# A change to a kernel

A Trainium2 kernel in Tile for eight cores. Each change is traced through the code before it is run; then its result is given, and at the end why.

## The inputs

From the reference program:

~~~python
kernel_name = 'mk_prb_d1_jaxref_r4_e43d69'
_drawn_inputs = setup_float32
def setup_float32(seed: int=0):
    np.random.seed(seed)
    _w = jnp.asarray
    def _L0_attn_setup():
        import jax, jax.numpy as jnp
        import numpy as np
        import math
        D_MODEL = 256
        NUM_HEADS = 16
        D_HEAD = D_MODEL // NUM_HEADS
        N_FREQ = D_HEAD // 2 + 1
        COMPRESSION_RATIO = 0.5
        def _spectral_filter(t, mask):
            tf = jnp.fft.rfft(t, axis=-1)
            tf = tf * mask
            return jnp.fft.irfft(tf, n=t.shape[-1], axis=-1).astype(t.dtype)
        key = jax.random.key(0)
        k_x, k_qkv, k_out, k_b, k_m = jax.random.split(key, 5)
        B, S = (2, 512)
        x = jax.random.normal(k_x, (B, S, D_MODEL), dtype=jnp.float32)
        w_qkv = jax.random.normal(k_qkv, (D_MODEL, 3 * D_MODEL), dtype=jnp.float32) / math.sqrt(D_MODEL)
        w_out = jax.random.normal(k_out, (D_MODEL, D_MODEL), dtype=jnp.float32) / math.sqrt(D_MODEL)
        b_out = jax.random.normal(k_b, (D_MODEL,), dtype=jnp.float32) * 0.01
        init_logit = math.log(COMPRESSION_RATIO / (1.0 - COMPRESSION_RATIO))
        mask_logits = init_logit + 0.1 * jax.random.normal(k_m, (N_FREQ,), dtype=jnp.float32)
        return {'x': x, 'w_qkv': w_qkv, 'w_out': w_out, 'b_out': b_out, 'mask_logits': mask_logits}
    _L0_attn_in = _L0_attn_setup()
    def _L0_ffn_setup():
        import jax, jax.numpy as jnp
        import numpy as np
        import math
        BETA = 0.9
        THRESHOLD = 1.0
        NUM_STEPS = 5
        ALPHA = 2.0
        @jax.custom_vjp
        def spike_fn(u):
            return (u > 0).astype(u.dtype)
        def _spike_fwd(u):
            return (spike_fn(u), u)
        def _spike_bwd(u, g):
            s = jnp.pi / 2.0 * ALPHA * u
            return (g * (ALPHA / 2.0) / (1.0 + s * s),)
        spike_fn.defvjp(_spike_fwd, _spike_bwd)
        key = jax.random.key(0)
        k1, k2, k3 = jax.random.split(key, 3)
        n_embd = 256
        x = jax.random.normal(k1, (4, 512, n_embd), dtype=jnp.float32)
        W_fc = jax.random.normal(k2, (4 * n_embd, n_embd), dtype=jnp.float32) / math.sqrt(n_embd)
        W_proj = jax.random.normal(k3, (n_embd, 4 * n_embd), dtype=jnp.float32) / math.sqrt(4 * n_embd)
        return {'x': x, 'W_fc': W_fc, 'W_proj': W_proj}
    _L0_ffn_in = _L0_ffn_setup()
    _d = {'L0_attn_x': _L0_attn_in['x'], 'L0_attn_w_qkv': _L0_attn_in['w_qkv'], 'L0_attn_w_out': _L0_attn_in['w_out'], 'L0_attn_b_out': _L0_attn_in['b_out'], 'L0_attn_mask_logits': _L0_attn_in['mask_logits'], 'L0_ffn_W_fc': _L0_ffn_in['W_fc'], 'L0_ffn_W_proj': _L0_ffn_in['W_proj']}
    _x0 = _d['L0_attn_x']
    _d['L0_attn_x'] = jax.random.normal(jax.random.fold_in(jax.random.key(0), 1), (2, 2048, 256), dtype=_x0.dtype)
    del _x0
    return _d
def setup_float32(seed=0):
    import zlib
    import numpy as np
    out = dict(_drawn_inputs(seed))
    spreads = {}
    factors = {'L0_attn_b_out': 7.009, 'L0_attn_mask_logits': 35.705}
    for name, (base, spread) in spreads.items():
        noise = np.random.default_rng([zlib.crc32(name.encode()), seed]).standard_normal(out[name].shape)
        drawn = base * np.exp(spread * noise) if base else spread * noise
        out[name] = jnp.asarray(drawn.astype(out[name].dtype))
    for name, factor in factors.items():
        out[name] = (out[name] * factor).astype(out[name].dtype)
    return out
def setup_inputs():
    return {k: jnp.asarray(v).astype(jnp.bfloat16) for k, v in setup_float32(0).items()}
~~~

## The kernel

This version passes the check below.

~~~python
import math
from contextlib import ExitStack
import ml_dtypes
import numpy as np
import concourse.bass as bass
import concourse.tile as tile
from concourse import mybir
from concourse.kernels.custom_comms.operand import DstId, remote_transfer
from concourse.libnrt import (
    PhysicalAddress,
    get_dma_mask_from_physical,
    logical_to_physical_core_id,
)
BF = mybir.dt.bfloat16
F32 = mybir.dt.float32
I16 = mybir.dt.int16
ALU = mybir.AluOpType
ACTF = mybir.ActivationFunctionType
ET = mybir.EngineType
P = 128
SC = 128.0 / math.log(2.0)
BIAS3 = math.log(3.0) + 0.0011
ONES2 = float(np.array([0x3F803F80], np.uint32).view(np.float32)[0])
GROUPS = [list(range(8))]
def input_shard_spec():
    return {"L0_attn_x": ("core_a", ("core_b", "hbm"), None)}
def _consts():
    k = np.arange(P)
    ident = np.eye(P, dtype=np.float32)
    sel = np.zeros((P, P), np.float32)
    for m in range(P):
        sel[(m // 32) * 32 + 16 + m % 16, m] = 1.0
    blk = (k[:, None] // 16 == k[None, :] // 16)
    even = ((k // 16) % 2 == 0)[None, :]
    cbf = np.concatenate([ident, sel, blk & even, blk & ~even], 1).astype(np.float32)
    f = np.arange(9)[:, None]
    ang = 2 * np.pi * f * (k % 16)[None, :] / 16
    w = np.full((9, 1), 2.0)
    w[0] = w[8] = 1.0
    gw = w / 64.0 * SC
    cs = np.concatenate([np.cos(ang), np.sin(ang), np.cos(ang) * gw, np.sin(ang) * gw], 1).astype(np.float32)
    return cbf, cs
def _phys(arm, logical):
    return logical_to_physical_core_id(logical, arm.node_id_4, trn_type="TRN2")
def _pick(ps, pd, n, taken):
    free = get_dma_mask_from_physical(ps, pd) & ~taken
    got = [e for e in range(16) if free >> e & 1][:n]
    assert len(got) == n
    return sum(1 << e for e in got)
def kernel(tc, ins, outs):
    nc = tc.nc
    out = outs[0]
    x = ins["L0_attn_x"]
    cbf_np, cs_np = _consts()
    with ExitStack() as es:
        cp = es.enter_context(tc.sbuf_pool(name="const", bufs=1))
        sp = es.enter_context(tc.sbuf_pool(name="work", bufs=2))
        pp = es.enter_context(tc.sbuf_pool(name="probs", bufs=24))
        ps = es.enter_context(tc.psum_pool(name="ps", bufs=3))
        pv = es.enter_context(tc.psum_pool(name="pv", bufs=2))
        es.enter_context(tc.manual_schedule(engines={ET.PE, ET.Activation, ET.DVE, ET.SP}))
        def S():
            return ps.tile([P, 2, 512], F32, name="s")
        def SB():
            return ps.tile([P, 2, 1024], BF, name="s")
        clk = {"A": 0.0, "D": 0.0}
        def evac(dst, src, cols, eng=None):
            ca, cd = clk["A"] + 50 + 0.833 * cols, clk["D"] + 65 + 1.04 * cols
            if eng == "A" or (eng is None and ca <= cd):
                clk["A"] = ca
                nc.scalar.copy(dst, src)
            else:
                clk["D"] = cd
                nc.vector.tensor_copy(dst, src)
        x_sb = cp.tile([P, 4, 256], BF, name="x_sb")
        xv = x[0].rearrange("(p t) d -> p t d", p=P)
        ml = cp.tile([9, 1], BF, name="ml")
        wqkv = cp.tile([P, 2, 768], BF, name="wqkv")
        cbf = cp.tile([P, 512], BF, name="cbf")
        cs = cp.tile([9, 512], F32, name="cs")
        wfc = cp.tile([P, 8, 256], BF, name="wfc")
        wpr = cp.tile([P, 2, 1024], BF, name="wpr")
        b_sb = cp.tile([P, 256], BF, name="b_sb")
        wo = cp.tile([P, 4, 256], BF, name="wo")
        nc.sync.dma_start(out=x_sb[:, 0:2], in_=xv[:, 0:2])
        nc.scalar.dma_start(out=wqkv[:], in_=ins["L0_attn_w_qkv"].rearrange("(k p) n -> p k n", p=P))
        nc.sync.dma_start(out=ml[:], in_=ins["L0_attn_mask_logits"].rearrange("(p o) -> p o", o=1))
        nc.scalar.preload_act_table_set("natural_log_exp_and_others")
        nc.sync.dma_start(out=cs[:], in_=nc.inline_tensor(cs_np, name="c_cs")[:])
        nc.sync.dma_start(out=cbf[:], in_=nc.inline_tensor(cbf_np.astype(ml_dtypes.bfloat16), name="c_bf")[:])
        nc.sync.dma_start(out=x_sb[:, 2:4], in_=xv[:, 2:4])
        nc.sync.dma_start(out=wfc[:], in_=ins["L0_ffn_W_fc"].rearrange("(f p) d -> p f d", p=P))
        nc.sync.dma_start(out=wpr[:], in_=ins["L0_ffn_W_proj"].rearrange("(k p) f -> p k f", p=P))
        ident = cbf[:, 0:P]
        sel = cbf[:, P : 2 * P]
        every = cp.tile([P, 8, 4, 256], BF, name="every")
        vaug = cp.tile([P, 4, 4, 16, 32], BF, name="vaug")
        nc.gpsimd.memset(every[:].rearrange("p a b c -> p (a b c)").bitcast(F32), 0.0)
        def vaug_ones(s):
            nc.gpsimd.memset(vaug[:, s].rearrange("p t h i -> p (t h i)").bitcast(F32)
                             .rearrange("p (a i) -> p a i", i=16)[:, :, 8:16], ONES2)
        vaug_ones(0)
        st = cp.tile([P, 4, 6], F32, name="st")
        mv = cp.tile([P, 4, 2], F32, name="mv")
        lnv = cp.tile([P, 4], F32, name="lnv")
        rstd = cp.tile([P, 4], F32, name="rstd")
        xn = cp.tile([P, 4, 256], BF, name="xn")
        xnT = cp.tile([P, 2, 512], BF, name="xnT")
        def stats(h):
            for t in (2 * h, 2 * h + 1):
                nc.vector.bn_stats(st[:, t, :], x_sb[:, t, :])
            for t in (2 * h, 2 * h + 1):
                nc.vector.bn_aggr(mv[:, t, :], st[:, t, :])
        eps = cp.tile([P, 1], F32, name="eps")
        nc.vector.memset(eps[:], 1e-5)
        def rs(h):
            sl = slice(2 * h, 2 * h + 2)
            nc.scalar.activation(lnv[:, sl], mv[:, sl, 1], ACTF.Ln, bias=eps[:, 0:1])
            nc.scalar.activation(rstd[:, sl], lnv[:, sl], ACTF.Exp, scale=-0.5)
        def norm(h):
            for t in (2 * h, 2 * h + 1):
                nc.vector.tensor_scalar(xn[:, t, :], x_sb[:, t, :], mv[:, t, 0:1], rstd[:, t : t + 1], ALU.subtract, ALU.mult)
        nl = cp.tile([9, 1], F32, name="nl")
        m2 = cp.tile([9, 1], F32, name="m2")
        acs = cp.tile([9, 2 * P], F32, name="acs")
        bd = cp.tile([P, 2, P], BF, name="bd")
        wqT = cp.tile([P, 4, P], BF, name="wqT")
        wq2 = cp.tile([P, 2, 512], BF, name="wq2")
        nc.vector.tensor_scalar(nl[:], ml[:], -1.0, 44.0, ALU.mult, ALU.min)
        nc.scalar.activation(m2[:], nl[:], ACTF.Exp)
        nc.scalar.activation(m2[:], m2[:], ACTF.Ln, bias=1.0)
        nc.scalar.activation(m2[:], m2[:], ACTF.Exp, scale=-2.0)
        stats(0)
        nc.vector.tensor_scalar(acs[:], cs[:, 2 * P : 4 * P], m2[:, 0:1], None, ALU.mult)
        rs(0)
        norm(0)
        wqT_ps = pv.tile([P, 1024], BF, name="acc")
        for hf in range(2):
            for kd in range(2):
                nc.tensor.transpose(wqT_ps[:, (hf * 2 + kd) * P : (hf * 2 + kd + 1) * P],
                                    wqkv[:, kd, hf * P : (hf + 1) * P], ident)
        nc.scalar.copy(wqT[:].rearrange("p a b -> p (a b)"), wqT_ps[:, 0:512])
        bd_ps = pv.tile([P, 512], F32, name="acc")
        for j in range(2):
            nc.tensor.matmul(bd_ps[:, 0:P], lhsT=acs[:, j * P : (j + 1) * P], rhs=cs[:, j * P : (j + 1) * P],
                             start=j == 0, stop=j == 1)
        for par in range(2):
            nc.vector.tensor_tensor(bd[:, par, :], bd_ps[:, 0:P], cbf[:, (2 + par) * P : (3 + par) * P], ALU.mult)
        def wq2_half(hf):
            w_ps = S()
            for kd in range(2):
                nc.tensor.matmul(w_ps[:, 0, kd * 256 : (kd + 1) * 256], lhsT=wqT[:, hf * 2 + kd, :],
                                 rhs=bd[:].rearrange("p a b -> p (a b)"), start=True, stop=True)
            evac(wq2[:, :, hf * 256 : (hf + 1) * 256], w_ps[:, 0, :].rearrange("p (k n) -> p k n", k=2), 512)
        def xT(h):
            x_ps = SB()
            for kd in range(2):
                for t in range(2):
                    nc.tensor.transpose(x_ps[:, 0, kd * 256 + t * P : kd * 256 + (t + 1) * P],
                                        xn[:, 2 * h + t, kd * P : (kd + 1) * P], ident)
            for kd in range(2):
                evac(xnT[:, kd, h * 256 : (h + 1) * 256], x_ps[:, 0, kd * 256 : (kd + 1) * 256], 256, "DA"[kd] if h == 0 else "D")
        kv = cp.tile([P, 4, 2048], BF, name="kv")
        qT = cp.tile([P, 4, 512], BF, name="qT")
        def kproj(hf, lo, n, eng=None):
            k_ps = S()
            for kd in range(2):
                nc.tensor.matmul(k_ps[:, 0, 0:n], lhsT=wqkv[:, kd, 256 + hf * P : 256 + (hf + 1) * P],
                                 rhs=xnT[:, kd, lo : lo + n], start=kd == 0, stop=kd == 1)
            evac(kv[:, 0, hf * 512 + lo : hf * 512 + lo + n], k_ps[:, 0, 0:n], n, eng)
        def qproj(qds, h, eng=None):
            q_ps = S()
            for i, qd in enumerate(qds):
                for kd in range(2):
                    nc.tensor.matmul(q_ps[:, i // 2, (i % 2) * 256 : (i % 2 + 1) * 256], lhsT=wq2[:, kd, qd * P : (qd + 1) * P],
                                     rhs=xnT[:, kd, h * 256 : (h + 1) * 256], start=kd == 0, stop=kd == 1)
            n = len(qds)
            evac(qT[:, qds[0] : qds[0] + n, h * 256 : (h + 1) * 256],
                 q_ps[:].rearrange("p a (b c) -> p (a b) c", b=2)[:, 0:n, :], n * 256, eng)
        def vproj():
            v_ps = S()
            for t in range(4):
                for kd in range(2):
                    nc.tensor.matmul(v_ps[:, t // 2, (t % 2) * 256 : (t % 2) * 256 + 256],
                                     lhsT=xnT[:, kd, t * P : (t + 1) * P], rhs=wqkv[:, kd, 512:768],
                                     start=kd == 0, stop=kd == 1)
            evac(kv[:, 0, 1024:2048], v_ps[:].rearrange("p a b -> p (a b)"), 1024, "D")
        def vaug_fill(s):
            nc.gpsimd.tensor_copy(
                vaug[:, s, :, :, 0:16],
                kv[:, s, 1024:2048].rearrange("p (t h i) -> p t h i", t=4, h=16))
        probs = {}
        def scores(u):
            h, qd, s, tp = u
            hf = qd // 2
            for a in range(2):
                sc = S()
                for k in range(2):
                    t = 2 * tp + k
                    for b in range(2):
                        g = 2 * a + b
                        nc.tensor.matmul(sc[:, b, k * 256 : (k + 1) * 256],
                                         lhsT=kv[32 * g : 32 * g + 32, s, hf * 512 + t * P : hf * 512 + (t + 1) * P],
                                         rhs=qT[32 * g : 32 * g + 32, qd, h * 256 : (h + 1) * 256],
                                         start=True, stop=True, tile_position=(32 * g, 0))
                if clk["D"] + 2403 < clk["A"] + 904:
                    clk["D"] += 2403
                    tt = pp.tile([P, 2, 512], BF, name="T", bufs=3)
                    ee = pp.tile([P, 2, 512], BF, name="E", bufs=6)
                    mm = pp.tile([P, 2, 512], BF, name="M", bufs=6)
                    nc.vector.tensor_scalar(tt[:].bitcast(I16), sc[:], 16384.0, 0.0, ALU.add, ALU.max)
                    nc.vector.tensor_scalar(ee[:].bitcast(I16), tt[:].bitcast(I16), 0x7F80, None, ALU.bitwise_and)
                    nc.vector.tensor_scalar(mm[:].bitcast(I16), tt[:].bitcast(I16), 0x7F, 0x3F00, ALU.bitwise_and, ALU.bitwise_or)
                    nc.vector.tensor_tensor(mm[:], tt[:], mm[:], ALU.mult)
                    probs[u, a] = [ee, mm]
                else:
                    clk["A"] += 904
                    pt = pp.tile([P, 2, 512], BF, name="pt", bufs=14)
                    nc.scalar.activation(pt[:], sc[:], ACTF.Exp, bias=BIAS3, scale=1.0 / SC)
                    probs[u, a] = [pt]
        acc = {}
        npv = {}
        def pvmm(u):
            h, qd, s, tp = u
            key = (h, qd // 2)
            if key not in acc:
                acc[key] = pv.tile([P, 2, 256], F32, name="acc")
            npv.setdefault(key, 0)
            first, last = npv[key] == 0, npv[key] == 15
            ops = []
            for k in range(2):
                for n in range(2):
                    for g in range(4):
                        lst = probs[u, g // 2]
                        if n < len(lst):
                            ops.append((g, 2 * tp + k, lst[n][:, g % 2, k * 256 : (k + 1) * 256]))
            seen = [0] * 4
            total = [sum(1 for o in ops if o[0] == g) for g in range(4)]
            for g, t, rhs in ops:
                hd = (qd // 2) * 8 + 2 * g + qd % 2
                nc.tensor.matmul(acc[key][32 * g : 32 * g + 32, qd % 2, :], lhsT=vaug[:, s, t, hd, :], rhs=rhs,
                                 start=first and seen[g] == 0, stop=last and seen[g] == total[g] - 1,
                                 tile_position=(0, 32 * g))
                seen[g] += 1
            npv[key] += 1
        onorm = cp.tile([P, 4, 512], BF, name="onorm")
        def finish(h, hf, final):
            o = sp.tile([P, 512], BF, name="o")
            evac(o[:], acc[h, hf][:].rearrange("p a b -> p (a b)"), 512, "D" if final else None)
            d_ps = S()
            nc.tensor.matmul(d_ps[:, 0, :], lhsT=sel, rhs=o[:], start=True, stop=True)
            r = sp.tile([P, 512], F32, name="r")
            nc.scalar.activation(r[:], d_ps[:, 0, :], ACTF.Ln)
            nc.scalar.activation(r[:], r[:], ACTF.Exp, scale=-1.0)
            clk["A"] += 1000
            eng = nc.vector if final else nc.gpsimd
            eng.tensor_tensor(onorm[:, 2 * hf : 2 * hf + 2, h * 256 : (h + 1) * 256],
                              o[:].rearrange("p (a b) -> p a b", a=2), r[:].rearrange("p (a b) -> p a b", a=2), ALU.mult)
        base = cp.tile([P, 4, 256], F32, name="base")
        wfcT = cp.tile([P, 2, 1024], BF, name="wfcT")
        wprT = cp.tile([P, 8, 256], BF, name="wprT")
        hT = cp.tile([P, 8, 512], BF, name="hT")
        def f_wfc(kd):
            tp = SB()
            for f in range(8):
                nc.tensor.transpose(tp[:, 0, f * P : (f + 1) * P], wfc[:, f, kd * P : (kd + 1) * P], ident)
            evac(wfcT[:, kd, :], tp[:, 0, :], 1024)
        def f_wpr(kd):
            tp = SB()
            for f in range(8):
                nc.tensor.transpose(tp[:, 0, f * P : (f + 1) * P], wpr[:, kd, f * P : (f + 1) * P], ident)
            evac(wprT[:, :, kd * P : (kd + 1) * P], tp[:, 0, :].rearrange("p (f b) -> p f b", f=8), 1024)
        def f_h(f2):
            hp = S()
            for b in range(2):
                f = 2 * f2 + b
                for kd in range(2):
                    nc.tensor.matmul(hp[:, b, :], lhsT=wfcT[:, kd, f * P : (f + 1) * P], rhs=xnT[:, kd, :],
                                     start=kd == 0, stop=kd == 1)
            hr = sp.tile([P, 2, 512], F32, name="hr")
            nc.scalar.activation(hr[:], hp[:], ACTF.Relu)
            clk["A"] += 904
            nc.gpsimd.tensor_tensor(hT[:, 2 * f2 : 2 * f2 + 2, :], hr[:], hr[:], ALU.mult)
        y = cp.tile([P, 1024], F32, name="y")
        def f_y():
            yp = S()
            for t in range(4):
                for f in range(8):
                    nc.tensor.matmul(yp[:, t // 2, (t % 2) * 256 : (t % 2) * 256 + 256], lhsT=hT[:, f, t * P : (t + 1) * P],
                                     rhs=wprT[:, f, :], start=f == 0, stop=f == 7)
            evac(y[:], yp[:].rearrange("p a b -> p (a b)"), 1024)
        def f_scan():
            cnt = cp.tile([P, 1024], F32, name="cnt")
            mem = cp.tile([P, 1024], F32, name="mem")
            spk = cp.tile([P, 1024], F32, name="spk")
            nc.gpsimd.tensor_copy(mem[:], y[:])
            for n in range(5):
                nc.gpsimd.tensor_scalar(spk[:], mem[:], 1.0, None, ALU.is_gt)
                if n == 0:
                    nc.gpsimd.tensor_copy(cnt[:], spk[:])
                else:
                    nc.gpsimd.tensor_tensor(cnt[:], cnt[:], spk[:], ALU.add)
                if n < 4:
                    nc.gpsimd.tensor_scalar(mem[:], mem[:], 0.9, None, ALU.mult)
                    nc.gpsimd.tensor_tensor(mem[:], mem[:], y[:], ALU.add)
                    nc.gpsimd.tensor_tensor(mem[:], mem[:], spk[:], ALU.subtract)
            nc.gpsimd.tensor_scalar(cnt[:], cnt[:], 0.2, None, ALU.mult)
            bfl = base[:].rearrange("p a b -> p (a b)")
            nc.gpsimd.tensor_tensor(bfl, cnt[:], x_sb[:].rearrange("p a b -> p (a b)"), ALU.add)
            for t in range(4):
                nc.gpsimd.tensor_tensor(base[:, t, :], base[:, t, :], b_sb[:], ALU.add)
        def late_loads():
            nc.sync.dma_start(out=b_sb[:], in_=ins["L0_attn_b_out"].rearrange("(o d) -> o d", o=1).broadcast_to([P, 256]))
            wov = ins["L0_attn_w_out"].rearrange("(hf j par i) d -> j i hf par d", hf=2, j=4, par=2, i=16)
            for j in range(4):
                for hf in range(2):
                    nc.sync.dma_start(out=wo[32 * j : 32 * j + 16, 2 * hf : 2 * hf + 2, :], in_=wov[j, :, hf])
        mine = cp.tile([P, 4, 256], BF, name="mine")
        opt = {}
        def oproj(h, hf):
            if h not in opt:
                opt[h] = S()
            for t in range(2):
                for qd in (2 * hf, 2 * hf + 1):
                    nc.tensor.matmul(opt[h][:, 0, t * 256 : (t + 1) * 256],
                                     lhsT=onorm[:, qd, (2 * h + t) * P : (2 * h + t + 1) * P],
                                     rhs=wo[:, qd, :], start=qd == 0 and t == 0, stop=qd == 3 and t == 1)
        def omine(h):
            nc.vector.tensor_tensor(mine[:, 2 * h : 2 * h + 2, :].rearrange("p a b -> p (a b)"), opt[h][:, 0, :],
                                    base[:, 2 * h : 2 * h + 2, :].rearrange("p a b -> p (a b)"), ALU.add)
            clk["D"] += 600
        def send(h):
            sl = slice(2 * h, 2 * h + 2)
            for arm in tc.SwitchCoreId([ET.Pool], n=512):
                me = arm.logical
                r0 = me - me % 8
                if me % 8 == 0:
                    cc.wait_inc(cc.sems[1 + h], 8 * 7, acquire=[every[:, 1:8, sl]])
                else:
                    pa = PhysicalAddress.from_phys(_phys(arm, r0))
                    m = _pick(arm.pa.phys, pa.phys, 8, 0)
                    cc.remote_dma_fused([remote_transfer(
                        dst_ids=[DstId(rid=pa.rid, pnc=pa.pnc)], dma_engine_mask=m,
                        remote_sem=cc.sems[1 + h].sem, src=mine[:, sl], dst=every[:, me % 8, sl])])
        ov = out.rearrange("b (c p t) d -> (b c) p t d", c=4, p=P)
        def store(h):
            sl = slice(2 * h, 2 * h + 2)
            nc.sync.dma_start(out=ov[0, :, sl], in_=mine[:, sl])
            nc.sync.dma_start(out=ov[1:8, :, sl].rearrange("r p t d -> p r t d"), in_=every[:, 1:8, sl])
        cc = None
        def exchange():
            nonlocal cc
            cc = es.enter_context(tc.collective(replica_groups=GROUPS, shared_outs=[kv[:], every[:]], sems=3))
            for arm in tc.SwitchCoreId([ET.Pool], n=512):
                me = arm.logical
                taken, transfers = 0, []
                for d in range(1, 4):
                    peer = me - me % 4 + (me % 4 + d) % 4
                    pa = PhysicalAddress.from_phys(_phys(arm, peer))
                    m = _pick(arm.pa.phys, pa.phys, 5, taken)
                    taken |= m
                    transfers.append(remote_transfer(
                        dst_ids=[DstId(rid=pa.rid, pnc=pa.pnc)], dma_engine_mask=m,
                        remote_sem=cc.sems[0].sem, src=kv[:, 0, :], dst=kv[:, d, :]))
                cc.remote_dma_fused(transfers)
            cc.wait_inc(cc.sems[0], 15, acquire=[kv[:, d, :] for d in range(1, 4)])
            vaug_fill(0)
            for s in range(1, 4):
                vaug_ones(s)
            for s in range(1, 4):
                vaug_fill(s)
            nc.gpsimd.memset(wo[:], 0.0)
            late_loads()
        units = [(0, qd, 0, tp) for qd in range(4) for tp in range(2)]
        units += [(0, qd, s, tp) for qd in range(4) for s in range(1, 4) for tp in range(2)]
        units += [(1, qd, s, tp) for qd in range(4) for s in range(4) for tp in range(2)]
        fill = {
            0: [lambda: stats(1), lambda: rs(1), lambda: norm(1), lambda: xT(1), lambda: kproj(0, 256, 256, "D")],
            1: [lambda: qproj([1], 0, "D")],
            2: [lambda: vproj()],
            3: [lambda: kproj(1, 0, 512, "D"), lambda: exchange(), lambda: wq2_half(1), lambda: qproj([2, 3], 0)],
            9: [lambda: f_wfc(0)], 10: [lambda: f_wfc(1)], 11: [lambda: f_wpr(0)], 12: [lambda: f_wpr(1)],
            13: [lambda: f_h(0)], 14: [lambda: f_h(1)], 15: [lambda: f_h(2)], 16: [lambda: f_h(3)],
            19: [lambda: f_y(), lambda: f_scan()],
            22: [lambda: qproj([0, 1, 2, 3], 1)],
            40: [lambda: oproj(0, 0), lambda: oproj(0, 1), lambda: omine(0), lambda: send(0), lambda: store(0)],
        }
        wq2_half(0)
        xT(0)
        kproj(0, 0, 256, "D")
        qproj([0], 0, "A")
        clk["A"], clk["D"] = 0.0, 0.0
        LAG = 3
        pend = []
        def drain_one(final=False):
            e = pend.pop(0)
            pvmm(e)
            key = (e[0], e[1] // 2)
            if npv[key] == 16:
                finish(*key, final)
        for i, u in enumerate(units):
            scores(u)
            pend.append(u)
            for fn in fill.get(i, []):
                fn()
            while len(pend) > LAG and i >= 4:
                drain_one()
        oproj(1, 0)
        while pend:
            drain_one(len(pend) == 1)
        oproj(1, 1)
        omine(1)
        send(1)
        store(1)
~~~

## The check

Each version is built for the chip and then run in the instruction-level simulator with its race detector on. The run must end, and the outputs must be finite and agree with the reference within bounds. A version can fail by a data race, a semaphore race, a deadlock, NaN or inf, wrong values, a read of memory that it has not written, or a refusal by the build. The simulator fills memory that was never written with NaN and refuses most reads of bytes that still belong to an earlier tile. Tile gives a tile its slot at its first write; tiles of one tag take their slots in the order in which the code first writes them, while other ready work may be reordered; a deadlock over slots is found when the kernel is built.

## Change 1, to the kernel above

~~~diff
--- before.py
+++ after.py
@@ -82,17 +82,27 @@
         wpr = cp.tile([P, 2, 1024], BF, name="wpr")
         b_sb = cp.tile([P, 256], BF, name="b_sb")
         wo = cp.tile([P, 4, 256], BF, name="wo")
+        wqv = ins["L0_attn_w_qkv"].rearrange("(k p) n -> p k n", p=P)
         nc.sync.dma_start(out=x_sb[:, 0:2], in_=xv[:, 0:2])
-        nc.scalar.dma_start(out=wqkv[:], in_=ins["L0_attn_w_qkv"].rearrange("(k p) n -> p k n", p=P))
-        nc.sync.dma_start(out=ml[:], in_=ins["L0_attn_mask_logits"].rearrange("(p o) -> p o", o=1))
+        nc.scalar.dma_start(out=ml[:], in_=ins["L0_attn_mask_logits"].rearrange("(p o) -> p o", o=1))
         nc.scalar.preload_act_table_set("natural_log_exp_and_others")
+        nc.sync.dma_start(out=cbf[:], in_=nc.inline_tensor(cbf_np.astype(ml_dtypes.bfloat16), name="c_bf")[:])
+        nc.sync.dma_start(out=wqkv[:, :, 0:256], in_=wqv[:, :, 0:256])
         nc.sync.dma_start(out=cs[:], in_=nc.inline_tensor(cs_np, name="c_cs")[:])
-        nc.sync.dma_start(out=cbf[:], in_=nc.inline_tensor(cbf_np.astype(ml_dtypes.bfloat16), name="c_bf")[:])
+        nc.sync.dma_start(out=wqkv[:, :, 256:768], in_=wqv[:, :, 256:768])
         nc.sync.dma_start(out=x_sb[:, 2:4], in_=xv[:, 2:4])
         nc.sync.dma_start(out=wfc[:], in_=ins["L0_ffn_W_fc"].rearrange("(f p) d -> p f d", p=P))
         nc.sync.dma_start(out=wpr[:], in_=ins["L0_ffn_W_proj"].rearrange("(k p) f -> p k f", p=P))
+        nc.sync.dma_start(out=b_sb[:], in_=ins["L0_attn_b_out"].rearrange("(o d) -> o d", o=1).broadcast_to([P, 256]))
         ident = cbf[:, 0:P]
         sel = cbf[:, P : 2 * P]
+        warm = cp.tile([P, 512], BF, name="warm")
+        nc.vector.memset(warm[:], 0.0)
+        warm_ps = S()
+        def warmup(n):
+            for _ in range(n):
+                nc.tensor.matmul(warm_ps[:, 0, :], lhsT=warm[:, 0:P], rhs=warm[:], start=True, stop=True)
+        warmup(11)
         every = cp.tile([P, 8, 4, 256], BF, name="every")
         vaug = cp.tile([P, 4, 4, 16, 32], BF, name="vaug")
         nc.gpsimd.memset(every[:].rearrange("p a b c -> p (a b c)").bitcast(F32), 0.0)
@@ -126,11 +136,11 @@
         bd = cp.tile([P, 2, P], BF, name="bd")
         wqT = cp.tile([P, 4, P], BF, name="wqT")
         wq2 = cp.tile([P, 2, 512], BF, name="wq2")
+        stats(0)
         nc.vector.tensor_scalar(nl[:], ml[:], -1.0, 44.0, ALU.mult, ALU.min)
         nc.scalar.activation(m2[:], nl[:], ACTF.Exp)
         nc.scalar.activation(m2[:], m2[:], ACTF.Ln, bias=1.0)
         nc.scalar.activation(m2[:], m2[:], ACTF.Exp, scale=-2.0)
-        stats(0)
         nc.vector.tensor_scalar(acs[:], cs[:, 2 * P : 4 * P], m2[:, 0:1], None, ALU.mult)
         rs(0)
         norm(0)
@@ -281,36 +291,37 @@
             nc.scalar.activation(hr[:], hp[:], ACTF.Relu)
             clk["A"] += 904
             nc.gpsimd.tensor_tensor(hT[:, 2 * f2 : 2 * f2 + 2, :], hr[:], hr[:], ALU.mult)
-        y = cp.tile([P, 1024], F32, name="y")
+        y = cp.tile([P, 4, 256], F32, name="y")
         def f_y():
             yp = S()
             for t in range(4):
                 for f in range(8):
                     nc.tensor.matmul(yp[:, t // 2, (t % 2) * 256 : (t % 2) * 256 + 256], lhsT=hT[:, f, t * P : (t + 1) * P],
                                      rhs=wprT[:, f, :], start=f == 0, stop=f == 7)
-            evac(y[:], yp[:].rearrange("p a b -> p (a b)"), 1024)
-        def f_scan():
-            cnt = cp.tile([P, 1024], F32, name="cnt")
-            mem = cp.tile([P, 1024], F32, name="mem")
-            spk = cp.tile([P, 1024], F32, name="spk")
-            nc.gpsimd.tensor_copy(mem[:], y[:])
-            for n in range(5):
-                nc.gpsimd.tensor_scalar(spk[:], mem[:], 1.0, None, ALU.is_gt)
-                if n == 0:
-                    nc.gpsimd.tensor_copy(cnt[:], spk[:])
-                else:
-                    nc.gpsimd.tensor_tensor(cnt[:], cnt[:], spk[:], ALU.add)
-                if n < 4:
-                    nc.gpsimd.tensor_scalar(mem[:], mem[:], 0.9, None, ALU.mult)
-                    nc.gpsimd.tensor_tensor(mem[:], mem[:], y[:], ALU.add)
-                    nc.gpsimd.tensor_tensor(mem[:], mem[:], spk[:], ALU.subtract)
-            nc.gpsimd.tensor_scalar(cnt[:], cnt[:], 0.2, None, ALU.mult)
-            bfl = base[:].rearrange("p a b -> p (a b)")
-            nc.gpsimd.tensor_tensor(bfl, cnt[:], x_sb[:].rearrange("p a b -> p (a b)"), ALU.add)
+            evac(y[:].rearrange("p a b -> p (a b)"), yp[:].rearrange("p a b -> p (a b)"), 1024)
+        xb = cp.tile([P, 4, 256], F32, name="xb")
+        cnt = cp.tile([P, 4, 256], F32, name="cnt")
+        mem = cp.tile([P, 4, 256], F32, name="mem")
+        tmp = cp.tile([P, 4, 256], F32, name="tmp")
+        def f_xb():
             for t in range(4):
-                nc.gpsimd.tensor_tensor(base[:, t, :], base[:, t, :], b_sb[:], ALU.add)
+                nc.gpsimd.tensor_tensor(xb[:, t, :], x_sb[:, t, :], b_sb[:], ALU.add)
+        def f_scan(h):
+            def F(tl):
+                return tl[:, 2 * h : 2 * h + 2, :].rearrange("p a b -> p (a b)")
+            c, m, a, yh = F(cnt), F(mem), F(tmp), F(y)
+            G = nc.gpsimd
+            G.tensor_scalar(c, yh, 1.0, None, ALU.is_gt)
+            G.scalar_tensor_tensor(a, yh, 0.9, yh, ALU.mult, ALU.add)
+            G.tensor_tensor(m, c, a, ALU.subtract)
+            for n in range(4):
+                if n < 3:
+                    G.scalar_tensor_tensor(a, m, 0.9, yh, ALU.mult, ALU.subtract)
+                G.scalar_tensor_tensor(c, m, -1.0, c, ALU.is_lt, ALU.add)
+                if n < 3:
+                    G.scalar_tensor_tensor(m, m, -1.0, a, ALU.is_lt, ALU.add)
+            G.scalar_tensor_tensor(F(base), c, 0.2, F(xb), ALU.mult, ALU.add)
         def late_loads():
-            nc.sync.dma_start(out=b_sb[:], in_=ins["L0_attn_b_out"].rearrange("(o d) -> o d", o=1).broadcast_to([P, 256]))
             wov = ins["L0_attn_w_out"].rearrange("(hf j par i) d -> j i hf par d", hf=2, j=4, par=2, i=16)
             for j in range(4):
                 for hf in range(2):
@@ -335,13 +346,13 @@
                 me = arm.logical
                 r0 = me - me % 8
                 if me % 8 == 0:
-                    cc.wait_inc(cc.sems[1 + h], 8 * 7, acquire=[every[:, 1:8, sl]])
+                    cc.wait_inc(cc.sems[3 + h], 8 * 7, acquire=[every[:, 1:8, sl]])
                 else:
                     pa = PhysicalAddress.from_phys(_phys(arm, r0))
                     m = _pick(arm.pa.phys, pa.phys, 8, 0)
                     cc.remote_dma_fused([remote_transfer(
                         dst_ids=[DstId(rid=pa.rid, pnc=pa.pnc)], dma_engine_mask=m,
-                        remote_sem=cc.sems[1 + h].sem, src=mine[:, sl], dst=every[:, me % 8, sl])])
+                        remote_sem=cc.sems[3 + h].sem, src=mine[:, sl], dst=every[:, me % 8, sl])])
         ov = out.rearrange("b (c p t) d -> (b c) p t d", c=4, p=P)
         def store(h):
             sl = slice(2 * h, 2 * h + 2)
@@ -350,45 +361,46 @@
         cc = None
         def exchange():
             nonlocal cc
-            cc = es.enter_context(tc.collective(replica_groups=GROUPS, shared_outs=[kv[:], every[:]], sems=3))
+            cc = es.enter_context(tc.collective(replica_groups=GROUPS, shared_outs=[kv[:], every[:]], sems=5))
             for arm in tc.SwitchCoreId([ET.Pool], n=512):
                 me = arm.logical
-                taken, transfers = 0, []
                 for d in range(1, 4):
                     peer = me - me % 4 + (me % 4 + d) % 4
                     pa = PhysicalAddress.from_phys(_phys(arm, peer))
-                    m = _pick(arm.pa.phys, pa.phys, 5, taken)
-                    taken |= m
-                    transfers.append(remote_transfer(
+                    m = _pick(arm.pa.phys, pa.phys, 16, 0)
+                    cc.remote_dma_fused([remote_transfer(
                         dst_ids=[DstId(rid=pa.rid, pnc=pa.pnc)], dma_engine_mask=m,
-                        remote_sem=cc.sems[0].sem, src=kv[:, 0, :], dst=kv[:, d, :]))
-                cc.remote_dma_fused(transfers)
-            cc.wait_inc(cc.sems[0], 15, acquire=[kv[:, d, :] for d in range(1, 4)])
+                        remote_sem=cc.sems[d - 1].sem, src=kv[:, 0, :], dst=kv[:, d, :])])
             vaug_fill(0)
             for s in range(1, 4):
                 vaug_ones(s)
+            nc.gpsimd.memset(wo[:].rearrange("p a b -> p (a b)").bitcast(F32), 0.0)
+            late_loads()
             for s in range(1, 4):
+                cc.wait_inc(cc.sems[s - 1], 16, acquire=[kv[:, s, :]])
                 vaug_fill(s)
-            nc.gpsimd.memset(wo[:], 0.0)
-            late_loads()
-        units = [(0, qd, 0, tp) for qd in range(4) for tp in range(2)]
+            f_xb()
+        units = [(0, 2 * hf + par, 0, tp) for hf in range(2) for tp in range(2) for par in range(2)]
         units += [(0, qd, s, tp) for qd in range(4) for s in range(1, 4) for tp in range(2)]
         units += [(1, qd, s, tp) for qd in range(4) for s in range(4) for tp in range(2)]
         fill = {
-            0: [lambda: stats(1), lambda: rs(1), lambda: norm(1), lambda: xT(1), lambda: kproj(0, 256, 256, "D")],
-            1: [lambda: qproj([1], 0, "D")],
+            1: [lambda: xT(1), lambda: kproj(0, 256, 256, "D")],
             2: [lambda: vproj()],
             3: [lambda: kproj(1, 0, 512, "D"), lambda: exchange(), lambda: wq2_half(1), lambda: qproj([2, 3], 0)],
             9: [lambda: f_wfc(0)], 10: [lambda: f_wfc(1)], 11: [lambda: f_wpr(0)], 12: [lambda: f_wpr(1)],
             13: [lambda: f_h(0)], 14: [lambda: f_h(1)], 15: [lambda: f_h(2)], 16: [lambda: f_h(3)],
-            19: [lambda: f_y(), lambda: f_scan()],
+            19: [lambda: f_y(), lambda: f_scan(0), lambda: f_scan(1)],
             22: [lambda: qproj([0, 1, 2, 3], 1)],
-            40: [lambda: oproj(0, 0), lambda: oproj(0, 1), lambda: omine(0), lambda: send(0), lambda: store(0)],
+            38: [lambda: oproj(0, 0), lambda: oproj(0, 1), lambda: omine(0), lambda: send(0), lambda: store(0)],
         }
         wq2_half(0)
         xT(0)
         kproj(0, 0, 256, "D")
         qproj([0], 0, "A")
+        qproj([1], 0, "D")
+        stats(1)
+        rs(1)
+        norm(1)
         clk["A"], clk["D"] = 0.0, 0.0
         LAG = 3
         pend = []
@@ -403,7 +415,7 @@
             pend.append(u)
             for fn in fill.get(i, []):
                 fn()
-            while len(pend) > LAG and i >= 4:
+            while len(pend) > LAG and i >= 3:
                 drain_one()
         oproj(1, 0)
         while pend:
~~~

### Trace

1. The diff, in order.
 - Loads: `wqkv` arrives in two SP pieces, columns 0:256 and 256:768. `ml` moves to the Activation queue. `cbf` comes earlier, and `b_sb` moves up from `late_loads`.
 - `warm` [P,512] BF is new, with a DVE memset, one `ps` tile `warm_ps` and 11 matmuls.
 - `stats(0)` moves above the mask arithmetic.
 - `y` becomes [P,4,256]. `xb`, `cnt`, `mem`, `tmp` are F32 in `cp`. `f_xb` is new and `f_scan(h)` is rewritten with `scalar_tensor_tensor` on Pool.
 - `send` uses `sems[3 + h]`.
 - `exchange` has five semaphores, three separate 16-engine transfers, three waits of 16, an earlier `wo` memset and loads, then `f_xb`.
 - The first eight units are reordered. `qproj([1])`, `stats(1)`, `rs(1)`, `norm(1)` move before the loop. The unit-40 work moves to 38, and draining starts at i = 3.

2. Loads. Does each read find its bytes? `wqT_ps` transposes `wqkv[:, kd, hf*P:(hf+1)*P]`, columns 0:256, which the first piece writes. `kproj` reads 256:512 and `vproj` reads 512:768, from the second piece. Both pieces are traced before their readers, so Tile draws the dependencies. `b_sb` is first read in `f_xb`, after its DMA in the code. `ml` is read by `nl` after its DMA. Closed.

3. Warm-up. `nc.vector.memset(warm[:], 0.0)` precedes the matmuls, so no NaN enters. `warm_ps[:, 0, :]` is 512 F32, one 2 KiB bank. All eleven use `start=True`, and the Trainium skill states that matmuls complete in program order. The tile is never read; its last accessor is matmul 11, after which its slot frees. It is the first `s` tile written, before `wq2_half(0)`. PSUM stays at 3×2 + 2×1 = 8 banks.

4. Scan arithmetic. The reference has mem0 = y, spk0 = y>1, then mem = 0.9·mem + y − spk.
 - Here c = spk0, a = 1.9y (as 0.9y + y), m = c − a = −mem1.
 - n = 0: a = 0.9m − y = −(0.9·mem1 + y); c += (m < −1), which is spk1; m = (m < −1) + a = −mem2. c reads m before m is overwritten.
 - n = 2 ends with m = −mem4. n = 3 only adds spk4.
 - c holds spk0..spk4, five terms. Negation is exact, so the thresholds round the same.
 - Last: base = 0.2c + x + b, only the order of the final adds changing.
 Is a half consistent? `f_y` writes t at flat t·256, so `y[:, 2h:2h+2]` holds tokens t = 2h, 2h+1, the same indexing as `x_sb` and `base`.

5. Are the Pool operands legal? All are SBUF, as required of GpSimd: `y`, `cnt`, `mem`, `tmp`, `xb`, `base`. The old scan already ran immediate compares and two-input ops there. `scalar_tensor_tensor` on Pool is new; the Trainium skill does not say whether that engine takes it, and no printed line settles it. Do consecutive Pool operations race? Each operates on the same partitions for input and output, so each core reads only its own writes; that alone does not order them, but they overlap only in tiles, and Tile draws the dependencies. A residual build risk stays.

6. Exchange counts. For d = 1, a core sends to `(me % 4 + 1) % 4` with `sems[0]` into `kv[:, 1]`. Each receiver thus has exactly one sender per d. The old 3 transfers × 5 engines met a wait of 15, and `send` has 8 engines × 7 senders for 8·7, so one increment per engine: 16 engines give 16, which `cc.wait_inc(cc.sems[s - 1], 16, ...)` expects. One writer and one semaphore per slot means no mixing of partial counts. `sems[3]` and `sems[4]` exist with `sems=5` and each receives 56 on the root.

7. Does `_pick(arm.pa.phys, pa.phys, 16, 0)` find 16? Its assertion needs every engine in the mask of each of the three peers. The mask's contents are not printed. The old greedy took 5 + 5 + 5 disjoint engines, which with equal masks needs at least 15; that fits a full mask without proving one. This stays open as a build risk.

8. Is the source complete? `kv[:, 0]` is written by `kproj(0,0,256)`, `kproj(0,256,256)` at fill 1, `vproj` at fill 2 and `kproj(1,0,512)` at fill 3 just before `exchange`. Nothing rewrites it. `vaug_fill(0)` only reads it beside the transfers. `vaug_fill(s)` follows the acquire of `kv[:, s, :]`, and the PE's first s ≥ 1 score is i = 8. Closed.

9. `wo`: 1024 BF become 512 F32 of zero, then eight DMAs overwrite rows 32j..32j+15. Tile orders the overlapping writes. `oproj` reads much later. SP's loads wait on a Pool memset that precedes the remote waits, so no cycle.

10. Unit order. i = 0 (qd0, tp0) needs K columns 0:256 and q0: present. i = 1 (qd1, tp0) needs q1: `qproj([1], 0, "D")` now precedes the loop. i = 2 (qd0, tp1) needs K 256:512: fill 1. i = 4 (qd2, tp0) needs `kproj(1,...)` and `qproj([2,3],0)`: fill 3. `xT(1)` at fill 1 reads `xn` from `norm(1)`, moved earlier.

11. Early drain. At i = 3 four units are pending and unit 0 is drained; `vaug_fill(0)` was traced in fill 3 and does not wait for a peer's data. At most four units, eight probability tiles, are outstanding: `pt` has 14. Could E or M (6) run out? DVE takes a tile only if A leads by over 1499, and each adds 2403 to D. Seven of eight would need a lead of many thousands, while one relu adds 904 and one finish 1000. Closed.

12. PSUM accumulation. Key (0,0): unit 0 starts, clearing the bits for the bank in each quadrant as the Trainium skill describes. Unit 1 writes columns 256:512 without start, where bits are clear, so it overwrites. Unit 2 adds to columns 0:256. Nothing starts again. Each key still counts 4 + 12 = 16 units. Live keys: (0,0) and (0,1) fill the two `acc` slots; (0,0) finishes with unit 19, before (1,0) begins at unit 32.

13. Unit 38. Unit 31 drains at i = 34, so `finish(0,1)` precedes `oproj(0,1)` at 38. `base` comes from fill 19. `qproj(...,1)` at fill 22 precedes unit 32.

14. Space, per partition in bytes. Constants: about 126 KiB, including `every`, `vaug`, `kv` at 16384 each, `hT` 8192, scan tiles 12288, `xb` 4096, `warm` 1024. Work: 2·(1024 + 2048 + 4096) = 14336. Probabilities: 29·2048 = 59392. About 198 KiB against roughly 208 KiB usable, beyond the 5 KiB margin.

15. Weighing. No race, count mismatch, slot cycle or value fault was found. What remains open is at build time: the 16-engine mask and Pool's `scalar_tensor_tensor`. The riskiest new access is the read of `kv[:, s, :]` after its own semaphore, closed by `cc.wait_inc(cc.sems[s - 1], 16, acquire=[kv[:, s, :]])`. The forecast is a pass, with a build refusal as the main alternative.

Verdict before the run: it passes the check (chance of passing: 77 in 100).

### Result

The version was refused by the build.

~~~text
ValueError: I-2424: Engine Pool is invalid for TensorScalarPtr instruction. Must be DVE. A scalar_tensor_tensor runs only on the Vector engine (DVE), and the compiler refuses the program. Use nc.vector.scalar_tensor_tensor
~~~

## Trying a fix

Step 5 left this build risk open: I-2424 refuses Pool's `TensorScalarPtr`, the form of all five `G.scalar_tensor_tensor` lines in `f_scan`. Each needs splitting into `tensor_scalar` and `tensor_tensor`, forms the old scan ran on Pool. Overwriting `m` with its comparison needs no new tile and spares DVE's queue.

~~~diff
--- before.py
+++ after.py
@@ -313,13 +313,17 @@
             G = nc.gpsimd
             G.tensor_scalar(c, yh, 1.0, None, ALU.is_gt)
-            G.scalar_tensor_tensor(a, yh, 0.9, yh, ALU.mult, ALU.add)
+            G.tensor_scalar(a, yh, 0.9, None, ALU.mult)
+            G.tensor_tensor(a, a, yh, ALU.add)
             G.tensor_tensor(m, c, a, ALU.subtract)
             for n in range(4):
                 if n < 3:
-                    G.scalar_tensor_tensor(a, m, 0.9, yh, ALU.mult, ALU.subtract)
-                G.scalar_tensor_tensor(c, m, -1.0, c, ALU.is_lt, ALU.add)
+                    G.tensor_scalar(a, m, 0.9, None, ALU.mult)
+                    G.tensor_tensor(a, a, yh, ALU.subtract)
+                G.tensor_scalar(m, m, -1.0, None, ALU.is_lt)
+                G.tensor_tensor(c, c, m, ALU.add)
                 if n < 3:
-                    G.scalar_tensor_tensor(m, m, -1.0, a, ALU.is_lt, ALU.add)
-            G.scalar_tensor_tensor(F(base), c, 0.2, F(xb), ALU.mult, ALU.add)
+                    G.tensor_tensor(m, m, a, ALU.add)
+            G.tensor_scalar(c, c, 0.2, None, ALU.mult)
+            G.tensor_tensor(F(base), c, F(xb), ALU.add)
         def late_loads():
             wov = ins["L0_attn_w_out"].rearrange("(hf j par i) d -> j i hf par d", hf=2, j=4, par=2, i=16)
~~~

No `scalar_tensor_tensor` remains. `a` takes 0.9·m − y before `m` becomes the spike, so `c` and the next `m` receive the same values as before. In-place operations stay on their own partitions, and no space is added. `is_lt` on Pool is new, though `is_gt` ran there. The refusal may have hidden a fault in the 16-engine masks, left open by step 7, or in the split exchange. A pass is likelier. Chance of passing: 80 in 100.

The patched version passed the check.

The run confirms that the build takes the split forms, `is_lt` on Pool included, and that the 16-engine masks and the split exchange pass with them; the patched version was not run on a chip. The patch cures the fault. It gives up the fusion: `f_scan(h)` now issues 23 Pool instructions instead of 14. The other place to mend is the engine, `nc.vector.scalar_tensor_tensor`, as the message proposes.

## Why change 1 failed

The rule that decides the case comes from the build's message: the engine is part of an instruction's legality, and this fused opcode is accepted on the Vector engine alone, whatever its operands' memory, shapes or order. Before the change the scan was protected because it spelled every step as a separate `tensor_copy`, `tensor_scalar` or `tensor_tensor`, and Pool takes all three.

On a chip. The build refuses this version, so no program exists and nothing reaches a chip.

The trace in hindsight. Step 5 reached the right lines and left them open: "`scalar_tensor_tensor` on Pool is new". Step 15 then ranked a refusal as a mere alternative to a pass. The legality of the operands' memory was treated as most of the question, and the opcode's engine was left as a residual risk. The printed kernel had a sign: no `scalar_tensor_tensor` stood on any engine in it. The Trainium skill's page "VectorE: DVE Perf Modes" names that instruction among those whose start partitions the back end compares.

Step 4's arithmetic holds, and the patched version keeps its negated recurrence. Step 7's open mask question is settled for the check by the patched version, which keeps `_pick(arm.pa.phys, pa.phys, 16, 0)`. Step 10 skips i = 3, which needs nothing new. Step 5's sentence about Pool cores sharing partitions was not what decided the case.

One claim in step 9 is loose: it rules out a cycle because the Pool memset precedes the remote waits, as if those waits held Pool. `cc.wait_inc` as called here does not itself hold Pool: it declares a count and holds this core's later accesses of the acquired buffer, here the reads of `kv[:, s, :]`. On Pool it is `vaug_fill(s)` for s ≥ 1 that waits for a peer's count; the memset touches no acquired buffer, so the conclusion stands.

To carry over. When a rewrite fuses Pool `tensor_scalar` and `tensor_tensor` pairs into `scalar_tensor_tensor`, check the engine that the opcode itself allows, apart from where its operands lie: the build takes it only on the Vector engine.
